# A change to a kernel

A Trainium2 kernel in raw Bass. Each change is traced through the code before it is run; then its result is given, and at the end why.

## The reference

~~~python
import numpy as np
import jax
import jax.numpy as jnp
def _softmax(x, axis=-1):
    return jax.nn.softmax(x, axis=axis)
def _gelu(x):
    return jax.nn.gelu(x, approximate=True)
def _silu(x):
    return jax.nn.silu(x)
def _sigmoid(x):
    return jax.nn.sigmoid(x)
def _layernorm(x, axis=-1, eps=1e-05):
    m = jnp.mean(x, axis=axis, keepdims=True)
    v = jnp.var(x, axis=axis, keepdims=True)
    return (x - m) / jnp.sqrt(v + eps)
def _scatter_add(tgt, idx, src, axis=0):
    return tgt.at[idx].add(src)
def _segment_sum(src, seg, n):
    return jax.ops.segment_sum(src, seg, n)
kernel_name = 'mk_adaln_d1_jaxref_r8_867e32'
def setup_inputs(seed: int=0):
    np.random.seed(seed)
    _w = jnp.asarray
    def _L0_attn_setup():
        import jax, jax.numpy as jnp
        import numpy as np
        import math
        D_MODEL = 128
        NUM_HEADS = 16
        D_K = D_MODEL // NUM_HEADS
        B, S = (2, 256)
        def _linear_weight(key, out_f, in_f):
            return jax.random.normal(key, (out_f, in_f), jnp.float32) * math.sqrt(2.0 / in_f)
        key = jax.random.key(seed)
        ks = jax.random.split(key, 5)
        x = jax.random.normal(ks[0], (B, S, D_MODEL), jnp.float32)
        return {'x': x, 'Wq': _linear_weight(ks[1], D_MODEL, D_MODEL), 'bq': jnp.zeros((D_MODEL,), jnp.float32), 'Wk': _linear_weight(ks[2], D_MODEL, D_MODEL), 'bk': jnp.zeros((D_MODEL,), jnp.float32), 'Wv': _linear_weight(ks[3], D_MODEL, D_MODEL), 'bv': jnp.zeros((D_MODEL,), jnp.float32), 'Wo': _linear_weight(ks[4], D_MODEL, D_MODEL), 'bo': jnp.zeros((D_MODEL,), jnp.float32)}
    _L0_attn_in = _L0_attn_setup()
    def _L0_ffn_setup():
        import jax, jax.numpy as jnp
        import numpy as np
        B, T, E = (2, 256, 128)
        NEXP, TOPK, INTER = (8, 2, 176)
        key = jax.random.key(seed)
        ks = jax.random.split(key, 5)
        s = 0.02
        return {'x': jax.random.normal(ks[0], (B, T, E), dtype=jnp.float32), 'gate_w': jax.random.normal(ks[1], (NEXP, E), dtype=jnp.float32) * s, 'wg': jax.random.normal(ks[2], (NEXP, INTER, E), dtype=jnp.float32) * s, 'wu': jax.random.normal(ks[3], (NEXP, INTER, E), dtype=jnp.float32) * s, 'wd': jax.random.normal(ks[4], (NEXP, E, INTER), dtype=jnp.float32) * s}
    _L0_ffn_in = _L0_ffn_setup()
    _L0_c = _w((lambda *s: np.random.randn(*s).astype(np.float32) * 0.05)(16, 128))
    _L0_wmod = _w((lambda *s: np.random.randn(*s).astype(np.float32) * 0.05)(128, 6 * 128) * 128 ** (-0.5))
    _d = {'L0_attn_x': _L0_attn_in['x'], 'L0_attn_Wq': _L0_attn_in['Wq'], 'L0_attn_bq': _L0_attn_in['bq'], 'L0_attn_Wk': _L0_attn_in['Wk'], 'L0_attn_bk': _L0_attn_in['bk'], 'L0_attn_Wv': _L0_attn_in['Wv'], 'L0_attn_bv': _L0_attn_in['bv'], 'L0_attn_Wo': _L0_attn_in['Wo'], 'L0_attn_bo': _L0_attn_in['bo'], 'L0_ffn_gate_w': _L0_ffn_in['gate_w'], 'L0_ffn_wg': _L0_ffn_in['wg'], 'L0_ffn_wu': _L0_ffn_in['wu'], 'L0_ffn_wd': _L0_ffn_in['wd'], 'L0_c': _L0_c, 'L0_wmod': _L0_wmod}
    _x0 = _d['L0_attn_x']
    _d['L0_attn_x'] = jax.random.normal(jax.random.fold_in(jax.random.key(seed), 1), (16, 512, 128), dtype=_x0.dtype)
    del _x0
    return _d
def reference(L0_attn_x, L0_attn_Wq, L0_attn_bq, L0_attn_Wk, L0_attn_bk, L0_attn_Wv, L0_attn_bv, L0_attn_Wo, L0_attn_bo, L0_ffn_gate_w, L0_ffn_wg, L0_ffn_wu, L0_ffn_wd, L0_c, L0_wmod):
    def _L0_attn_ref(x, Wq, bq, Wk, bk, Wv, bv, Wo, bo):
        import jax, jax.numpy as jnp
        import numpy as np
        import math
        D_MODEL = 128
        NUM_HEADS = 16
        D_K = D_MODEL // NUM_HEADS
        B, S = (2, 256)
        def _linear_weight(key, out_f, in_f):
            return jax.random.normal(key, (out_f, in_f), jnp.float32) * math.sqrt(2.0 / in_f)
        b, s, _ = x.shape
        q = jnp.einsum('bsd,ed->bse', x, Wq) + bq
        k = jnp.einsum('bsd,ed->bse', x, Wk) + bk
        v = jnp.einsum('bsd,ed->bse', x, Wv) + bv
        q = q.reshape(b, s, NUM_HEADS, D_K).transpose(0, 2, 1, 3)
        k = k.reshape(b, s, NUM_HEADS, D_K).transpose(0, 2, 1, 3)
        v = v.reshape(b, s, NUM_HEADS, D_K).transpose(0, 2, 1, 3)
        scores = jnp.einsum('bhqd,bhkd->bhqk', q, k) / math.sqrt(D_K)
        attn = jax.nn.softmax(scores, axis=-1)
        out = jnp.einsum('bhqk,bhkd->bhqd', attn, v)
        out = out.transpose(0, 2, 1, 3).reshape(b, s, D_MODEL)
        return jnp.einsum('bsd,ed->bse', out, Wo) + bo
    def _L0_ffn_ref(x, gate_w, wg, wu, wd):
        import jax, jax.numpy as jnp
        import numpy as np
        B, T, E = (2, 256, 128)
        NEXP, TOPK, INTER = (8, 2, 176)
        scores = jnp.einsum('btd,ed->bte', x, gate_w)
        topk_scores, topk_idx = jax.lax.top_k(scores, TOPK)
        topk_probs = jax.nn.softmax(topk_scores, axis=-1)
        onehot = jax.nn.one_hot(topk_idx, NEXP, dtype=x.dtype)
        gating = jnp.sum(onehot * topk_probs[..., None], axis=-2)
        g = jnp.einsum('btd,eid->btei', x, wg)
        u = jnp.einsum('btd,eid->btei', x, wu)
        h = jax.nn.silu(g) * u
        expert_out = jnp.einsum('btei,edi->bted', h, wd)
        y = jnp.sum(gating[..., None] * expert_out, axis=-2)
        return y
    x = L0_attn_x
    mod = (_silu(L0_c) @ L0_wmod).reshape(L0_c.shape[0], 6, 1, -1)
    sa, ca, ga, sb, cb, gb = (mod[:, 0], mod[:, 1], mod[:, 2], mod[:, 3], mod[:, 4], mod[:, 5])
    ga = (2 * (ga >= 0) - 1) * jnp.maximum(jnp.abs(ga), 0.25)
    gb = (2 * (gb >= 0) - 1) * jnp.maximum(jnp.abs(gb), 0.25)
    h = _layernorm(x, axis=-1) * (1 + ca) + sa
    x = x + ga * _L0_attn_ref(h, L0_attn_Wq, L0_attn_bq, L0_attn_Wk, L0_attn_bk, L0_attn_Wv, L0_attn_bv, L0_attn_Wo, L0_attn_bo)
    h = _layernorm(x, axis=-1) * (1 + cb) + sb
    x = x + gb * _L0_ffn_ref(h, L0_ffn_gate_w, L0_ffn_wg, L0_ffn_wu, L0_ffn_wd)
    return x
_drawn_inputs = setup_inputs
def setup_inputs(seed=0):
    import zlib
    import numpy as np
    out = dict(_drawn_inputs(seed))
    spreads = {'L0_attn_bq': (0.0, 0.687),
     'L0_attn_bk': (0.0, 0.8),
     'L0_attn_bv': (0.0, 0.1),
     'L0_attn_bo': (0.0, 0.327)}
    factors = {'L0_ffn_gate_w': 8.0, 'L0_ffn_wg': 8.0, 'L0_ffn_wu': 8.0, 'L0_ffn_wd': 8.0}
    for name, (base, spread) in spreads.items():
        noise = np.random.default_rng([zlib.crc32(name.encode()), seed]).standard_normal(out[name].shape)
        drawn = base * np.exp(spread * noise) if base else spread * noise
        out[name] = jnp.asarray(drawn.astype(out[name].dtype))
    for name, factor in factors.items():
        out[name] = (out[name] * factor).astype(out[name].dtype)
    return out
~~~

## The kernel

This version passes the check below. Parts that the changes do not touch are left out, as marked.

~~~python
import math
from contextlib import ExitStack
import concourse.bass as bass
import numpy as np
from concourse import mybir
F32 = mybir.dt.float32
BF16 = mybir.dt.bfloat16
ALU = mybir.AluOpType
ACT = mybir.ActivationFunctionType
AX = mybir.AxisListType
P = 128
NB, S, D = 16, 512, 128
NH, DK = 16, 8
NE, INTER = 8, 176
QT = S // P
NT = NB * QT
HID = NE * INTER
NC = HID // P
EPS = 1e-5
SCALE = 1.0 / math.sqrt(DK)
PAIRS = NH // 2
GROUP = 4
NG = NH // GROUP
NS = NB * NG
TERMS = 6
SIDE = 64
SHIFT = TERMS * DK
VW = 32
STACK_DMAS = 18
PRM = 16
RSTD, NMR, CA, SA, GA, GABO, CB, SB, GB = 0, 4, 8, 9, 10, 11, 12, 13, 14
ST_BANK, S_BANK, PV_BANK, MISC_BANK = 0, 3, 6, 7
TURN = 3
ROUTE_STEPS = 21
def lin(f, n, d):
    if d is None:
        return f(n)
    assert f(n + 4) - f(n + 2) == f(n + 2) - f(n)
    return d * (f(n + 2) - f(n)) + f(n)
def wait(eng, sem, f, n, d):
    v = lin(f, n, d)
    if not isinstance(v, int) or v > 0:
        eng.wait_ge(sem, v)
def batch_of(n, d):
    return n if d is None else d * 2 + n
def turn(i):
    last = NH * QT - 1
    before = i - TURN if i >= TURN else max(j for j in range(last + 1) if j % TURN == i % TURN) - last - 1
    return i % TURN, i - before
def misc_at(b, k):
    g, r = divmod(k, GROUP)
    s = NG * b + g
    if r == 0:
        step = ("shift", s + 1, NS)
    elif r == 1:
        step = ("o", s - 2, NS)
    else:
        step = {3: ("v", b + 1, NB), 6: ("oT", b - 1, NB), 7: ("y", b - 1, NB), 10: ("x1", b - 1, NB),
                11: ("hT", b + 2, NB), 14: ("q", b + 2, NB), 15: ("k", b + 2, NB)}.get(k)
    return step[:2] if step and 0 <= step[1] < step[2] else None
def misc_order():
    steps = [("hT", 0), ("q", 0), ("k", 0)]
    for b in range(-1, NB + 1):
        steps += [misc_at(b, k) for k in range(NH) if misc_at(b, k)]
    return {step: i for i, step in enumerate(steps)}
def misc2_at(n, c):
    step = {3: ("h", n + 1), 4: ("route", n + 1), 6: ("out", n - 1), 8: ("gates", n + 1)}.get(c)
    return step if step and 0 <= step[1] < NB else None
def misc2_order():
    steps = []
    for n in range(-1, NB + 1):
        steps += [misc2_at(n, c) for c in range(NC) if misc2_at(n, c)]
    return {step: i for i, step in enumerate(steps)}
def adaln_block(nc, x, Wq, bq, Wk, bk, Wv, bv, Wo, bo, gate_w, wg, wu, wd, c, wmod,
                ident_c, rows_c, rank_c, out):
    with ExitStack() as ctx:
        def sb(name, shape, dt=F32):
            return ctx.enter_context(nc.sbuf_tensor(name, shape, dt))
        def sem(name):
            return ctx.enter_context(nc.semaphore(name))
        q_parts_d = nc.dram_tensor("q_parts_d", [NB, 3, P, S], BF16, kind="Internal").ap()
        k_parts_d = nc.dram_tensor("k_parts_d", [NB, 3, P, S], BF16, kind="Internal").ap()
        prm_d = nc.dram_tensor("prm_d", [NB, P, PRM], F32, kind="Internal").ap()
        prm2_d = nc.dram_tensor("prm2_d", [NB, P, PRM], F32, kind="Internal").ap()
        x1_d = nc.dram_tensor("x1_d", [NB, S, D], F32, kind="Internal").ap()
        mv_d = nc.dram_tensor("mv_d", [NB, P, QT * 2], F32, kind="Internal").ap()
# ... lines 87 to 93 left out
        wqT, wkT, wvT, woT = (w_t[:, i, :] for i in range(4))
        bias = sb("bias", [P, 4])
# ... lines 96 to 113 left out
        x_all = probs[:, 0, :, :].rearrange("p a (t d) -> p (a t) d", d=D)
        ffn_nat = probs[:, 1, 0:3, 0:HID]
        ones_rows = probs[0:2, 1, 3, :].bitcast(BF16)
        q_st = [[sb(f"q_st{i}_{side}", [P, PAIRS, S], BF16) for side in range(2)] for i in range(2)]
        k_st = [sb(f"k_st{i}", [P, PAIRS, S], BF16) for i in range(2)]
        v_aug = [sb(f"v_aug{i}", [P, QT, NH, VW]) for i in range(2)]
        x_a = sb("x_a", [P, QT, D])
        prm_a = sb("prm_a", [P, PRM])
        x_n = sb("x_n", [P, QT, D])
        h_t = sb("h_t", [P, S])
        q32 = sb("q32", [P, S])
        k32 = sb("k32", [P, S])
        q_parts = sb("q_parts", [P, 3, S], BF16)
        k_parts = sb("k_parts", [P, 3, S], BF16)
        rest = sb("rest", [P, S])
        maxes = [sb(f"maxes{i}", [P, 2, 2, QT]) for i in range(2)]
        shift = [sb(f"shift{i}", [P, 2, 2, 2, QT], BF16) for i in range(2)]
        shift_t = [sb(f"shift_t{i}", [4 * 2 * QT, P], BF16) for i in range(2)]
        o_aug = [sb(f"o_aug{i}", [P, S]) for i in range(2)]
        o_rs = sb("o_rs", [P, QT, GROUP])
        o_n = sb("o_n", [P, QT, NH, DK])
        o_t = sb("o_t", [P, S])
        z = sb("z", [P, S])
        x_r = sb("x_r", [P, QT, D])
        prm_t = sb("prm_t", [P, PRM])
# ... lines 139 to 150 left out
        ps = ctx.enter_context(nc.psum_tensor("ps", [P, 8, S], F32))
        misc = ps[:, MISC_BANK, :]
        misc_bf = misc.bitcast(BF16)
        consts_loaded = sem("consts_loaded")
        x_all_loaded = [sem(f"x_all_loaded{i}") for i in range(4)]
        ffn_loaded = sem("ffn_loaded")
        c_ready = sem("c_ready")
        setup_filled = sem("setup_filled")
        setup_drained = sem("setup_drained")
        fills_done = sem("fills_done")
        ones_ready = sem("ones_ready")
        ones_stacked = sem("ones_stacked")
        zeros_ready = sem("zeros_ready")
        zeros_stacked = sem("zeros_stacked")
        dve_step = sem("dve_step")
        var_ready = sem("var_ready")
        rstd_ready = sem("rstd_ready")
        prm_ready = sem("prm_ready")
        prm_stored = sem("prm_stored")
        xa_loaded = sem("xa_loaded")
        xn_ready = sem("xn_ready")
        misc_filled = sem("misc_filled")
        misc_drained = sem("misc_drained")
        pool_step = sem("pool_step")
        split_ready = sem("split_ready")
        parts_stored = sem("parts_stored")
# ... lines 177 to 184 left out
        pv_ready = sem("pv_ready")
        pv_taken = sem("pv_taken")
# ... lines 187 to 213 left out
        at = misc_order()
        at2 = misc2_order()
        N_CONSTS = 14
        SETUP_W, SETUP_GC, SETUP_MOD, SETUP_FFN = 0, 1, 2, 3
        FFN_GROUPS = [(w, c0, min(4, NC - c0)) for w in range(3) for c0 in range(0, NC, 4)]
        N_SETUP = SETUP_FFN + len(FFN_GROUPS)
        FIRST, LOOP = 2, (NB - 4) // 2
        block = ctx.enter_context(nc.Block())
        @block.sync
        def _(sp):
            def load_const(dst, src):
                sp.dma_start(dst, src).then_inc(consts_loaded, 16)
# ... lines 226 to 262 left out
            def load_x_a(n, d):
                wait(sp, misc_drained, lambda n: at["hT", n - 1] + 1 if n else 0, n, d)
                b = batch_of(n, d)
                sp.dma_start(x_a[:, :, :], x[b].rearrange("(t p) d -> p t d", p=P)).then_inc(xa_loaded, 16)
                sp.dma_start(prm_a[:, :], prm_d[b]).then_inc(xa_loaded, 16)
            def load_x_r(n, d):
                wait(sp, misc_drained, lambda n: at["x1", n - 1] + 1 if n else 0, n, d)
                b = batch_of(n, d)
                sp.dma_start(x_r[:, :, :], x[b].rearrange("(t p) d -> p t d", p=P)).then_inc(xr_loaded, 16)
                sp.dma_start(prm_t[:, :], prm_d[b]).then_inc(xr_loaded, 16)
            def stack_shift(b, g, d):
                wait(sp, misc_drained, lambda b: at["shift", NG * b + g] + 1, b, d)
                for side in range(2):
                    for part in range(2):
                        row = SIDE * side + SHIFT + part
                        src = 2 * QT * (2 * side + part)
                        sp.dma_start(q_st[b % 2][side][row:row + 1, 2 * g:2 * g + 2, :],
                                     shift_t[g % 2][src:src + 2 * QT, :]).then_inc(shift_stacked, 16)
            def store_parts(n, d):
                b = batch_of(n, d)
                for i, (parts, dram) in enumerate(((q_parts, q_parts_d), (k_parts, k_parts_d))):
                    wait(sp, split_ready, lambda n: 2 * n + i + 1, n, d)
                    sp.dma_start(dram[b].rearrange("t r s -> r t s"), parts[:, :, :]).then_inc(parts_stored, 16)
            def load_stacks(n, d):
                b = batch_of(n, d)
                wait(sp, parts_stored, lambda n: 32 * (n + 1), n, d)
                if d is None and n <= 1:
                    sp.wait_ge(ones_stacked, 64)
                    sp.wait_ge(zeros_stacked, 128)
                for side in range(2):
                    lo, hi = SIDE * side, SIDE * (side + 1)
                    sp.dma_start(q_st[n % 2][side][lo + SHIFT:lo + SHIFT + 2, :, :],
                                 q_st[n % 2][1 - side][lo + SHIFT:lo + SHIFT + 2, :, :]).then_inc(stack_ready, 16)
                    for u in range(TERMS // 2):
                        dst = slice(lo + 2 * DK * u, lo + 2 * DK * (u + 1))
                        for st, dram, parts in ((q_st[n % 2][side], q_parts_d, ((0, 0), (1, 1), (0, 2))[u]),
                                                (k_st[n % 2], k_parts_d, ((1, 2), (1, 2), (0, 1))[u])):
                            first, second = parts
                            if first == second:
                                for t in range(2):
                                    sp.dma_start(st[lo + DK * (2 * u + t):lo + DK * (2 * u + t + 1), :, :],
                                                 dram[b, first, lo:hi, :].rearrange("(e j) s -> e j s", e=DK)
                                                 ).then_inc(stack_ready, 16)
                            else:
                                src = dram[b, first:second + 1:second - first, lo:hi, :]
                                sp.dma_start(st[dst, :, :].rearrange("p j s -> p (j s)"),
                                             src.rearrange("t (e j) s -> t e (j s)", e=DK)).then_inc(stack_ready, 16)
            def store_x1(n, d):
                wait(sp, stats_ready, lambda n: n + 1, n, d)
                b = batch_of(n, d)
                sp.dma_start(x1_d[b].rearrange("(t p) d -> p t d", p=P), x1_s[:, :, :]).then_inc(x1_stored, 16)
                sp.dma_start(mv_d[b], mv_b[:, :, :]).then_inc(x1_stored, 16)
            def batch(b, d=None):
                if b + 2 < NB:
                    load_x_a(b + 2, d)
                if 0 <= b < NB:
                    stack_shift(b, 1, d)
                if b + 1 < NB:
                    store_parts(b + 1, d)
                    load_stacks(b + 1, d)
                if 0 <= b - 1:
                    load_x_r(b - 1, d)
                if 0 <= b < NB:
                    stack_shift(b, 2, d)
                    stack_shift(b, 3, d)
                if 0 <= b - 1:
                    store_x1(b - 1, d)
                if b + 1 < NB:
                    stack_shift(b + 1, 0, d)
            load_x_a(0, None)
            for b in range(-1, FIRST):
                batch(b)
            with sp.Fori(0, LOOP) as d:
                batch(FIRST, d)
                batch(FIRST + 1, d)
            for b in range(FIRST + 2 * LOOP, NB + 1):
                batch(b)
            sp.wait_ge(x1_stored, 32 * NB)
            sp.dma_start(mv[:, :, :].rearrange("p (b t) k -> p b (t k)", b=NB), mv_d.rearrange("b p k -> p b k")
                         ).then_inc(mv_loaded, 16)
# ... lines 343 to 345 left out
            def load_x_b(n, d):
                wait(sp, misc2_drained, lambda n: at2["h", n - 1] + 1 if n else 0, n, d)
                b = batch_of(n, d)
                sp.dma_start(x_a[:, :, :], x1_d[b].rearrange("(t p) d -> p t d", p=P)).then_inc(xb_loaded, 16)
                sp.dma_start(prm_a[:, :], prm2_d[b]).then_inc(xb_loaded, 16)
            def load_x_z(n, d):
                wait(sp, misc2_drained, lambda n: at2["out", n - 1] + 1 if n else 0, n, d)
                b = batch_of(n, d)
                sp.dma_start(x_r[:, :, :], x1_d[b].rearrange("(t p) d -> p t d", p=P)).then_inc(z_loaded, 16)
                sp.dma_start(prm_t[:, :], prm2_d[b]).then_inc(z_loaded, 16)
            def store_out(n, d):
                wait(sp, misc2_drained, lambda n: at2["out", n] + 1, n, d)
                sp.dma_start(out[batch_of(n, d)].rearrange("(t p) d -> p t d", p=P), out_s[:, :, :]
                             ).then_inc(out_stored, 16)
            def ffn_block(n, d=None):
                if 0 <= n + 2 < NB:
                    load_x_b(n + 2, d)
                if 0 <= n - 1:
                    store_out(n - 1, d)
                if 0 <= n < NB:
                    load_x_z(n, d)
# ... lines 367 to 376 left out
        def _(pe):
            def setup_bank(i):
                if i >= 2:
                    pe.wait_ge(setup_drained, i - 1)
                return ps[:, i % 2, :]
            pe.wait_ge(consts_loaded, 16 * N_CONSTS)
            bank = setup_bank(SETUP_W)
            for i in range(4):
                mm = pe.transpose(bank[:, P * i:P * (i + 1)], w_nat[:, i, :], ident[:, :])
            mm.then_inc(setup_filled, 1)
            bank = setup_bank(SETUP_GC)
            pe.transpose(bank[:, 0:NE], gw_nat[:, :], ident[0:NE, 0:NE])
# ... lines 389 to 394 left out
            for i in range(6):
                mm = pe.matmul(bank[:, NB * i:NB * (i + 1)], wmod_s[:, D * i:D * (i + 1)], c_t[:, :],
                               start=True, stop=True)
            mm.then_inc(setup_filled, 1)
            pe.wait_ge(ffn_loaded, 48)
            for i, (w, c0, n) in enumerate(FFN_GROUPS):
                bank = setup_bank(SETUP_FFN + i)
                for m in range(n):
                    mm = pe.transpose(bank[:, P * m:P * (m + 1)], ffn_nat[:, w, P * (c0 + m):P * (c0 + m + 1)],
                                      ident[:, :])
                mm.then_inc(setup_filled, 1)
            pe.wait_ge(setup_drained, N_SETUP)
            pe.wait_ge(fills_done, 6)
            def misc_step(kind, n, g, d):
                key = (lambda n: (kind, NG * n + g)) if kind in ("shift", "o") else (lambda n: (kind, n))
                wait(pe, misc_drained, lambda n: at[key(n)], n, d)
                if kind == "hT":
                    wait(pe, xn_ready, lambda n: n + 1, n, d)
                    for t in range(QT):
                        mm = pe.transpose(misc[:, P * t:P * (t + 1)], x_n[:, t, :], ident[:, :])
                elif kind == "q":
                    mm = pe.matmul(misc, wqT, h_t[:, :], start=True, stop=True)
                elif kind == "k":
                    mm = pe.matmul(misc, wkT, h_t[:, :], start=True, stop=True)
                elif kind == "v":
                    for t in range(QT):
                        mm = pe.matmul(misc[:, P * t:P * (t + 1)], h_t[:, P * t:P * (t + 1)], wvT,
                                       start=True, stop=True)
                elif kind == "shift":
                    wait(pe, shift_ready, lambda n: NG * n + g + 1, n, d)
                    mm = pe.transpose(misc_bf[0:8 * QT, 0:P],
                                      shift[g % 2][:, :, :, :, :].rearrange("p a b c q -> p (a b c q)"), identb[:, :])
                elif kind == "o":
                    wait(pe, pv_taken, lambda n: NG * n + g + 1, n, d)
                    for t in range(QT):
                        mm = pe.transpose(misc[:, P * t:P * (t + 1)], o_aug[g % 2][:, P * t:P * (t + 1)], ident[:, :])
# ... lines 431 to 436 left out
                elif kind == "x1":
                    for t in range(QT):
                        mm = pe.transpose(misc[:, P * t:P * (t + 1)], z[:, P * t:P * (t + 1)], ident[:, :])
                mm.then_inc(misc_filled, 1)
            def batch(b, d=None):
                for k in range(NH):
                    g, hh = divmod(k, GROUP)
                    s = NG * b + g
                    exps, looks = 0 <= s < NS, 0 <= s + 2 < NS
                    side, j = hh % 2, 2 * g + hh // 2
                    hs, gs, bs = hh ^ 1, (g + 2) % NG, b + (g + 2) // NG
                    side_s, js = hs % 2, 2 * gs + hs // 2
                    for t in range(QT):
                        if exps:
                            if hh == 0 and t == 0:
                                wait(pe, shift_stacked, lambda b: 64 * (NG * b + g + 1), b, d)
                            bank, ago = turn(QT * k + t)
                            wait(pe, exps_done, lambda b: QT * (NH * b + k) + t + 1 - ago, b, d)
                            pe.matmul(ps[:, ST_BANK + bank, :], k_st[b % 2][:, j, P * t:P * (t + 1)],
                                      q_st[b % 2][side][:, j, :], start=True, stop=True).then_inc(st_ready, 1)
                        if looks:
                            if k == 8 and t == 0:
                                wait(pe, stack_ready, lambda b: 16 * STACK_DMAS * (b + 2), b, d)
                            bank, ago = turn(QT * (GROUP * gs + hh) + t)
                            wait(pe, maxes_done, lambda b: 16 * (NG * b + g + 2) + 4 * hh + t + 1 - ago, b, d)
                            pe.matmul(ps[:, S_BANK + bank, :], q_st[bs % 2][side_s][:, js, P * t:P * (t + 1)],
                                      k_st[bs % 2][:, js, :], start=True, stop=True).then_inc(scores_ready, 1)
                    if 0 <= s - 1 < NS:
                        gp, bp = (g - 1) % NG, b + (g - 1) // NG
                        if hh == 0:
                            wait(pe, exps_done, lambda b: 16 * (NG * b + g), b, d)
                            wait(pe, pv_taken, lambda b: NG * b + g - 1, b, d)
                            if gp == 0:
                                wait(pe, misc_drained, lambda b: at["v", b] + 1, b, d)
                        for i in range(GROUP):
                            mm = pe.matmul(ps[VW * i:VW * (i + 1), PV_BANK, :], v_aug[bp % 2][:, hh, GROUP * gp + i, :],
                                           probs[:, gp % 2, i, S * hh:S * (hh + 1)], start=(hh == 0), stop=(hh == QT - 1))
                        if hh == QT - 1:
                            mm.then_inc(pv_ready, 1)
                    step = misc_at(b, k)
                    if step:
                        kind, n = step
                        if kind in ("shift", "o"):
                            misc_step(kind, n // NG, n % NG, d)
                        else:
                            misc_step(kind, n, 0, d)
# ... lines 483 to 543 left out
        def _(act):
# ... lines 545 to 550 left out
            for i in range(2):
                act.copy(w_t[:, i, :].rearrange("p (h e j) -> p j h e", h=2, e=DK),
                         bank[:, P * i:P * (i + 1)].rearrange("p (j h e) -> p j h e", h=2, e=DK))
            act.copy(w_t[:, 2:4, :].rearrange("p a d -> p (a d)"), bank[:, 2 * P:4 * P]).then_inc(setup_drained, 1)
            act.wait_ge(setup_filled, SETUP_GC + 1)
            bank = ps[:, SETUP_GC % 2, :]
            act.copy(gw_t[:, :], bank[:, 0:NE])
            act.copy(bias[:, 2:4], bank[:, 34:36])
            act.copy(bias[:, 0:2], bank[:, 36:38])
            act.copy(c_t[:, :], bank[:, NE:NE + NB]).then_inc(setup_drained, 1)
            act.wait_ge(setup_filled, SETUP_MOD + 1)
            act.copy(mod[:, :, :].rearrange("p a b -> p (a b)"), ps[:, SETUP_MOD % 2, 0:6 * NB]).then_inc(setup_drained, 1)
            for i, (w, c0, n) in enumerate(FFN_GROUPS):
                act.wait_ge(setup_filled, SETUP_FFN + i + 1)
                act.copy((wg_t, wu_t, wd_t)[w][:, c0:c0 + n, :].rearrange("p k d -> p (k d)"),
                         ps[:, (SETUP_FFN + i) % 2, 0:P * n]).then_inc(setup_drained, 1)
            act.wait_ge(var_ready, 1)
            act.activation(rs4[:, 2, :], rs4[:, 1, :], ACT.Sqrt).then_inc(rstd_ready, 1)
            def normalise(n, d, loaded, filled, key, where, ready):
                wait(act, loaded, lambda n: 32 * (n + 1), n, d)
                wait(act, filled, lambda n: where[key, n - 1] + 1 if n else 0, n, d)
                for t in range(QT):
                    ins = act.activation(x_n[:, t, :], x_a[:, t, :], ACT.Identity,
                                         scale=prm_a[:, RSTD + t:RSTD + t + 1], bias=prm_a[:, NMR + t:NMR + t + 1])
                ins.then_inc(ready, 1)
            def misc_drain(kind, n, d):
                wait(act, misc_filled, lambda n: at[kind, n] + 1, n, d)
                if kind == "hT":
                    ins = act.activation(h_t[:, :], misc, ACT.Identity, scale=prm_a[:, CA:CA + 1], bias=prm_a[:, SA:SA + 1])
                elif kind in ("q", "k"):
                    full, high, col = (q32, q_parts[:, 0, :], 0) if kind == "q" else (k32, k_parts[:, 1, :], 1)
                    wait(act, parts_stored, lambda n: 32 * n, n, d)
                    act.activation(full[:, :], misc, ACT.Identity, bias=bias[:, col:col + 1])
                    ins = act.activation(high, misc, ACT.Identity, bias=bias[:, col:col + 1])
                elif kind == "v":
                    wait(act, pv_ready, lambda n: NG * (n - 1), n, d)
                    ins = act.copy(v_aug[n % 2][:, :, :, 0:DK], misc.rearrange("p (t h e) -> p t h e", t=QT, e=DK))
                elif kind == "oT":
                    ins = act.activation(o_t[:, :], misc, ACT.Identity, bias=bias[:, 2:3])
                elif kind == "y":
                    wait(act, xr_loaded, lambda n: 32 * (n + 1), n, d)
                    ins = act.activation(z[:, :], misc, ACT.Identity, scale=prm_t[:, GA:GA + 1], bias=prm_t[:, GABO:GABO + 1])
                ins.then_inc(misc_drained, 1)
            def batch(b, d=None):
                for k in range(NH):
                    g, hh = divmod(k, GROUP)
                    s = NG * b + g
                    if hh == 0 and 0 <= s - 2 < NS:
                        wait(act, pv_ready, lambda b: NG * b + g - 1, b, d)
                        if s - 4 >= 0:
                            wait(act, misc_filled, lambda b: at["o", NG * b + g - 4] + 1, b, d)
                        act.copy(o_aug[g % 2][:, :], ps[:, PV_BANK, :]).then_inc(pv_taken, 1)
                    if 0 <= s < NS:
                        for t in range(QT):
                            wait(act, st_ready, lambda b: QT * (NH * b + k) + t + 1, b, d)
                            act.activation(probs[:, g % 2, hh, S * t:S * (t + 1)], ps[:, ST_BANK + turn(QT * k + t)[0], :],
                                           ACT.Exp, scale=SCALE).then_inc(exps_done, 1)
                    if k == 8 and b + 2 < NB:
                        normalise(b + 2, d, xa_loaded, misc_filled, "hT", at, xn_ready)
                    step = misc_at(b, k)
                    if step and step[0] in ("hT", "q", "k", "v", "oT", "y"):
                        misc_drain(*step, d)
            normalise(0, None, xa_loaded, misc_filled, "hT", at, xn_ready)
            misc_drain("hT", 0, None)
            misc_drain("q", 0, None)
            misc_drain("k", 0, None)
            for b in range(-1, FIRST):
# ... lines 618 to 625 left out
            def ffn_block(n, d=None):
                for ch in range(NC):
                    if 0 <= n < NB:
                        par = (n + ch) % 2
                        wait(act, g_ready, lambda n: NC * n + ch + 1, n, d)
                        wait(act, su_done, lambda n: NC * n + ch - 1, n, d)
                        act.activation(silu[par], ps[:, par, :], ACT.Silu).then_inc(silu_done, 1)
                    if ch == 1 and 0 <= n + 1 < NB:
                        normalise(n + 1, d, xb_loaded, misc2_filled, "h", at2, xn2_ready)
# ... lines 635 to 645 left out
                    if ch == 6 and 0 <= n + 1 < NB:
                        wait(act, margin_ready, lambda n: n + 2, n, d)
                        act.activation(top[:, 5, :], top[:, 4, :], ACT.Tanh, scale=0.5).then_inc(tanh_ready, 1)
            for n in range(-1, FIRST):
                ffn_block(n)
# ... lines 651 to 656 left out
        def _(dve):
            steps = [0]
            def settled(ins):
                steps[0] += 1
                ins.then_inc(dve_step, 1)
                dve.wait_ge(dve_step, steps[0])
            def moments_to_rstd(asked, answered):
                settled(dve.tensor_scalar(rs4[:, 0, :], mv[:, :, 1], EPS, None, ALU.add))
                dve.reciprocal(rs4[:, 1, :], rs4[:, 0, :]).then_inc(asked, 1)
                dve.wait_ge(answered, 1)
                settled(dve.tensor_tensor(rs4[:, 3, :], rs4[:, 2, :], rs4[:, 2, :], ALU.mult))
                settled(dve.tensor_tensor(rs4[:, 3, :], rs4[:, 3, :], rs4[:, 0, :], ALU.mult))
                settled(dve.tensor_scalar(rs4[:, 3, :], rs4[:, 3, :], -0.5, 1.5, ALU.mult, ALU.add))
                rstd = prm[:, :, RSTD:RSTD + QT]
                settled(dve.tensor_tensor(rstd, rs4[:, 2, :].rearrange("p (b t) -> p b t", t=QT),
                                          rs4[:, 3, :].rearrange("p (b t) -> p b t", t=QT), ALU.mult))
                settled(dve.scalar_tensor_tensor(prm[:, :, NMR:NMR + QT], mv[:, :, 0].rearrange("p (b t) -> p b t", t=QT),
                                                 -1.0, rstd, ALU.mult, ALU.mult))
# ... lines 675 to 695 left out
            settled(dve.tensor_tensor(prm[:, :, GB], sign[:, 1, :], size[:, 1, :], ALU.mult))
            dve.tensor_scalar(prm[:, :, GABO], prm[:, :, GA], bias[:, 3:4], None, ALU.mult).then_inc(prm_ready, 1)
            def misc_drain(kind, n, g, d):
                key = (lambda n: (kind, NG * n + g)) if kind in ("shift", "o") else (lambda n: (kind, n))
                if kind == "shift":
                    wait(dve, misc_filled, lambda n: at[key(n)] + 1, n, d)
                    wait(dve, shift_stacked, lambda n: 64 * (NG * n + g - 1), n, d)
                    dve.tensor_copy(shift_t[g % 2][:, :], misc_bf[0:8 * QT, 0:P]).then_inc(misc_drained, 1)
                elif kind == "o":
                    wait(dve, misc_filled, lambda n: at[key(n)] + 1, n, d)
                    v = misc.rearrange("p (t i e) -> p t i e", t=QT, i=GROUP)
                    dve.reciprocal(o_rs[:, :, :], v[:, :, :, DK]).then_inc(o_rs_ready, 1)
                    wait(dve, o_rs_ready, lambda n: NG * n + g + 1, n, d)
                    dve.tensor_tensor(o_n[:, :, GROUP * g:GROUP * (g + 1), :], v[:, :, :, 0:DK],
                                      o_rs[:, :, :].unsqueeze(3).to_broadcast([P, QT, GROUP, DK]), ALU.mult
                                      ).then_inc(misc_drained, 1)
                elif kind == "x1":
                    wait(dve, misc_filled, lambda n: at[key(n)] + 1, n, d)
                    wait(dve, xr_loaded, lambda n: 32 * (n + 1), n, d)
                    wait(dve, x1_stored, lambda n: 32 * n, n, d)
                    dve.tensor_tensor(x1_s[:, :, :].rearrange("p t d -> p (t d)"), misc,
                                      x_r[:, :, :].rearrange("p t d -> p (t d)"), ALU.add).then_inc(misc_drained, 1)
                    wait(dve, misc_drained, lambda n: at[key(n)] + 1, n, d)
                    for t in range(QT):
                        ins = dve.bn_stats(st_b[:, t, :], x1_s[:, t, :])
                    ins.then_inc(x1_stats, 1)
            def batch(b, d=None):
                for k in range(NH):
                    g, hh = divmod(k, GROUP)
                    s = NG * b + g
                    if k == 12 and 0 <= b - 1:
                        wait(dve, x1_stats, lambda b: b, b, d)
                    if 0 <= s + 2 < NS:
                        hs = hh ^ 1
                        for t in range(QT):
                            wait(dve, scores_ready, lambda b: 16 * (NG * b + g + 2) + 4 * hh + t + 1, b, d)
                            bank = turn(QT * (GROUP * ((g + 2) % NG) + hh) + t)[0]
                            dve.tensor_reduce(maxes[g % 2][:, hs % 2, hs // 2, t:t + 1], ps[:, S_BANK + bank, :],
                                              AX.X, ALU.max).then_inc(maxes_done, 1)
                        if hh == GROUP - 1:
                            wait(dve, maxes_done, lambda b: 16 * (NG * b + g + 3), b, d)
                            if s >= 0:
                                wait(dve, misc_filled, lambda b: at["shift", NG * b + g] + 1, b, d)
                            m = maxes[g % 2][:, :, :, :].rearrange("p a c q -> p a (c q)")
                            high, low = (shift[g % 2][:, :, i, :, :].rearrange("p a c q -> p a (c q)") for i in range(2))
                            dve.tensor_scalar(high, m, -1.0, None, ALU.mult).then_inc(shift_high, 1)
                            wait(dve, shift_high, lambda b: NG * b + g + 3, b, d)
                            dve.scalar_tensor_tensor(low, m, -1.0, high, ALU.mult, ALU.subtract).then_inc(shift_ready, 1)
                    if k == 12 and 0 <= b - 1:
                        for t in range(QT):
                            ins = dve.bn_aggr(mv_b[:, t, :], st_b[:, t, :])
                        ins.then_inc(stats_ready, 1)
                    step = misc_at(b, k)
                    if step and step[0] in ("shift", "o"):
                        misc_drain(step[0], step[1] // NG, step[1] % NG, d)
                    elif step and step[0] == "x1":
                        misc_drain(step[0], step[1], 0, d)
            for b in range(-1, FIRST):
# ... lines 754 to 763 left out
            def router(n, d):
                done = [0]
                def step(ins):
                    done[0] += 1
                    i = done[0]
                    ins.then_inc(route_step, 1)
                    wait(dve, route_step, lambda n: ROUTE_STEPS * n + i, n, d)
                def wide(v):
                    return top[:, v, :].unsqueeze(2).to_broadcast([P, QT, NE])
# ... lines 773 to 795 left out
            def ffn_block(n, d=None):
                for ch in range(NC):
                    if 0 <= n < NB:
                        par = (n + ch) % 2
                        wait(dve, silu_done, lambda n: NC * n + ch + 1, n, d)
                        wait(dve, u_ready, lambda n: NC * n + ch + 1, n, d)
                        dve.tensor_tensor(su[par], silu[par], ps[:, 2 + par, :], ALU.mult).then_inc(su_done, 1)
                        wait(dve, su_done, lambda n: NC * n + ch + 1, n, d)
                        wait(dve, gate_ready, lambda n: NC * n + ch + 1, n, d)
                        before = {0: 1, 1: 1, 2: 4}.get(ch, 2)
                        wait(dve, down_done, lambda n: NC * n + ch - before, n, d)
                        dve.tensor_tensor(hid[ch % 3], su[par], ps[:, 4, :], ALU.mult).then_inc(hid_ready, 1)
                    if ch == 4 and 0 <= n + 1 < NB:
                        wait(dve, misc2_filled, lambda n: at2["route", n + 1] + 1, n, d)
# ... lines 810 to 823 left out
                ffn_block(n)
            with dve.Fori(0, LOOP) as d:
                ffn_block(FIRST, d)
                ffn_block(FIRST + 1, d)
            for n in range(FIRST + 2 * LOOP, NB + 1):
                ffn_block(n)
        @block.gpsimd
        def _(pool):
            pool.memset(ones_rows, 1.0).then_inc(ones_ready, 1)
            for i in range(2):
                for side in range(2):
                    pool.memset(q_st[i][side][SIDE * (1 - side):SIDE * (2 - side), :, :], 0.0).then_inc(zeros_ready, 1)
                    pool.wait_ge(zeros_ready, 2 * i + side + 1)
            for i in range(2):
                pool.memset(v_aug[i][:, :, :, DK + 1:VW], 0.0).then_inc(fills_done, 1)
                pool.memset(v_aug[i][:, :, :, DK:DK + 1], 1.0).then_inc(fills_done, 1)
            pool.wait_ge(consts_loaded, 16 * N_CONSTS)
            pool.tensor_copy(identb[:, :], ident[:, :]).then_inc(fills_done, 1)
            pool.tensor_copy(rows[:, :, :], rows_f[:, :, :]).then_inc(fills_done, 1)
            def split(kind, n, d):
                i = 0 if kind == "q" else 1
                full, parts, high, mid, low = (q32, q_parts, 0, 1, 2) if kind == "q" else (k32, k_parts, 1, 2, 0)
                wait(pool, misc_drained, lambda n: at[kind, n] + 1, n, d)
                pool.tensor_tensor(parts[:, mid, :], full[:, :], parts[:, high, :], ALU.subtract).then_inc(pool_step, 1)
                wait(pool, split_ready, lambda n: 2 * n + i, n, d)
                pool.tensor_tensor(rest[:, :], full[:, :], parts[:, high, :], ALU.subtract).then_inc(pool_step, 1)
                wait(pool, pool_step, lambda n: 4 * n + 2 * i + 2, n, d)
                pool.tensor_tensor(parts[:, low, :], rest[:, :], parts[:, mid, :], ALU.subtract).then_inc(split_ready, 1)
            def batch(b, d=None):
                if b + 1 < NB:
                    split("q", b + 1, d)
                    split("k", b + 1, d)
            for b in range(-1, FIRST):
                batch(b)
            with pool.Fori(0, LOOP) as d:
                batch(FIRST, d)
                batch(FIRST + 1, d)
            for b in range(FIRST + 2 * LOOP, NB + 1):
                batch(b)
_INS = ["L0_attn_x", "L0_attn_Wq", "L0_attn_bq", "L0_attn_Wk", "L0_attn_bk", "L0_attn_Wv", "L0_attn_bv",
        "L0_attn_Wo", "L0_attn_bo", "L0_ffn_gate_w", "L0_ffn_wg", "L0_ffn_wu", "L0_ffn_wd", "L0_c", "L0_wmod"]
def shape_constants():
    ident = np.eye(P, dtype=np.float32)
    unit_expert = np.arange(HID) // INTER
    rows = (unit_expert[None, :] == np.arange(3 * NE)[:, None] % NE).reshape(3 * NE, NC, P)
    rank = np.broadcast_to(np.arange(NE, 0, -1, dtype=np.float32), (P, QT, NE))
    return {"ident_c": ident, "rows_c": rows.astype(np.float32), "rank_c": np.ascontiguousarray(rank)}
def kernel(**inputs):
    import concourse.bacc as bacc
    from concourse.bass_utils import run_bass_kernel_spmd
    nc = bacc.Bacc("TRN2", target_bir_lowering=False, num_devices=1)
    arrays = {name: np.ascontiguousarray(inputs[name]) for name in _INS}
    arrays.update(shape_constants())
    args = [nc.dram_tensor(name, a.shape, mybir.dt.from_np(a.dtype), kind="ExternalInput").ap()
            for name, a in arrays.items()]
    args.append(nc.dram_tensor("out", (NB, S, D), F32, kind="ExternalOutput").ap())
    adaln_block(nc, *args)
    result = run_bass_kernel_spmd(nc, [arrays], core_ids=[0])
    return result.results[0]["out"]
~~~

## The check

Each version is built for the chip and then run in the instruction-level simulator with its race detector on. The run must end, and the outputs must be finite and agree with the reference within bounds. A version can fail by a data race, a semaphore race, a deadlock, NaN or inf, wrong values, a read of memory that it has not written, or a refusal by the build. The simulator fills memory that was never written with NaN and refuses most reads of bytes that still belong to an earlier tile.

## Change 1, to the kernel above

~~~diff
--- before.py
+++ after.py
@@ -55,8 +55,8 @@
     elif r == 1:
         step = ("o", s - 2, NS)
     else:
-        step = {3: ("v", b + 1, NB), 6: ("oT", b - 1, NB), 7: ("y", b - 1, NB), 10: ("x1", b - 1, NB),
-                11: ("hT", b + 2, NB), 14: ("q", b + 2, NB), 15: ("k", b + 2, NB)}.get(k)
+        step = {2: ("hT", b + 2, NB), 3: ("v", b + 1, NB), 6: ("oT", b - 1, NB), 7: ("q", b + 2, NB),
+                10: ("k", b + 2, NB), 11: ("y", b - 1, NB), 14: ("x1", b - 1, NB)}.get(k)
     return step[:2] if step and 0 <= step[1] < step[2] else None
 def misc_order():
     steps = [("hT", 0), ("q", 0), ("k", 0)]
@@ -120,12 +120,13 @@
         x_a = sb("x_a", [P, QT, D])
         prm_a = sb("prm_a", [P, PRM])
         x_n = sb("x_n", [P, QT, D])
-        h_t = sb("h_t", [P, S])
+        h_t = [sb(f"h_t{i}", [P, S]) for i in range(2)]
         q32 = sb("q32", [P, S])
         k32 = sb("k32", [P, S])
         q_parts = sb("q_parts", [P, 3, S], BF16)
         k_parts = sb("k_parts", [P, 3, S], BF16)
         rest = sb("rest", [P, S])
+        one = sb("one", [P, 1])
         maxes = [sb(f"maxes{i}", [P, 2, 2, QT]) for i in range(2)]
         shift = [sb(f"shift{i}", [P, 2, 2, 2, QT], BF16) for i in range(2)]
         shift_t = [sb(f"shift_t{i}", [4 * 2 * QT, P], BF16) for i in range(2)]
@@ -159,6 +160,7 @@
         setup_drained = sem("setup_drained")
         fills_done = sem("fills_done")
         ones_ready = sem("ones_ready")
+        one_ready = sem("one_ready")
         ones_stacked = sem("ones_stacked")
         zeros_ready = sem("zeros_ready")
         zeros_stacked = sem("zeros_stacked")
@@ -318,18 +320,20 @@
                 if 0 <= b < NB:
                     stack_shift(b, 1, d)
                 if b + 1 < NB:
-                    store_parts(b + 1, d)
                     load_stacks(b + 1, d)
                 if 0 <= b - 1:
                     load_x_r(b - 1, d)
                 if 0 <= b < NB:
                     stack_shift(b, 2, d)
                     stack_shift(b, 3, d)
+                if b + 2 < NB:
+                    store_parts(b + 2, d)
                 if 0 <= b - 1:
                     store_x1(b - 1, d)
                 if b + 1 < NB:
                     stack_shift(b + 1, 0, d)
             load_x_a(0, None)
+            store_parts(0, None)
             for b in range(-1, FIRST):
                 batch(b)
             with sp.Fori(0, LOOP) as d:
@@ -413,12 +417,12 @@
                     for t in range(QT):
                         mm = pe.transpose(misc[:, P * t:P * (t + 1)], x_n[:, t, :], ident[:, :])
                 elif kind == "q":
-                    mm = pe.matmul(misc, wqT, h_t[:, :], start=True, stop=True)
+                    mm = pe.matmul(misc, wqT, h_t[n % 2][:, :], start=True, stop=True)
                 elif kind == "k":
-                    mm = pe.matmul(misc, wkT, h_t[:, :], start=True, stop=True)
+                    mm = pe.matmul(misc, wkT, h_t[n % 2][:, :], start=True, stop=True)
                 elif kind == "v":
                     for t in range(QT):
-                        mm = pe.matmul(misc[:, P * t:P * (t + 1)], h_t[:, P * t:P * (t + 1)], wvT,
+                        mm = pe.matmul(misc[:, P * t:P * (t + 1)], h_t[n % 2][:, P * t:P * (t + 1)], wvT,
                                        start=True, stop=True)
                 elif kind == "shift":
                     wait(pe, shift_ready, lambda n: NG * n + g + 1, n, d)
@@ -576,12 +580,11 @@
             def misc_drain(kind, n, d):
                 wait(act, misc_filled, lambda n: at[kind, n] + 1, n, d)
                 if kind == "hT":
-                    ins = act.activation(h_t[:, :], misc, ACT.Identity, scale=prm_a[:, CA:CA + 1], bias=prm_a[:, SA:SA + 1])
+                    ins = act.activation(h_t[n % 2][:, :], misc, ACT.Identity, scale=prm_a[:, CA:CA + 1], bias=prm_a[:, SA:SA + 1])
                 elif kind in ("q", "k"):
-                    full, high, col = (q32, q_parts[:, 0, :], 0) if kind == "q" else (k32, k_parts[:, 1, :], 1)
-                    wait(act, parts_stored, lambda n: 32 * n, n, d)
-                    act.activation(full[:, :], misc, ACT.Identity, bias=bias[:, col:col + 1])
-                    ins = act.activation(high, misc, ACT.Identity, bias=bias[:, col:col + 1])
+                    full, i = (q32, 0) if kind == "q" else (k32, 1)
+                    wait(act, split_ready, lambda n: 2 * (n - 1) + i + 1, n, d)
+                    ins = act.activation(full[:, :], misc, ACT.Identity, bias=bias[:, i:i + 1])
                 elif kind == "v":
                     wait(act, pv_ready, lambda n: NG * (n - 1), n, d)
                     ins = act.copy(v_aug[n % 2][:, :, :, 0:DK], misc.rearrange("p (t h e) -> p t h e", t=QT, e=DK))
@@ -595,17 +598,17 @@
                 for k in range(NH):
                     g, hh = divmod(k, GROUP)
                     s = NG * b + g
-                    if hh == 0 and 0 <= s - 2 < NS:
-                        wait(act, pv_ready, lambda b: NG * b + g - 1, b, d)
-                        if s - 4 >= 0:
-                            wait(act, misc_filled, lambda b: at["o", NG * b + g - 4] + 1, b, d)
-                        act.copy(o_aug[g % 2][:, :], ps[:, PV_BANK, :]).then_inc(pv_taken, 1)
-                    if 0 <= s < NS:
-                        for t in range(QT):
+                    for t in range(QT):
+                        if hh == 0 and t == 2 and 0 <= s - 2 < NS:
+                            wait(act, pv_ready, lambda b: NG * b + g - 1, b, d)
+                            if s - 4 >= 0:
+                                wait(act, misc_filled, lambda b: at["o", NG * b + g - 4] + 1, b, d)
+                            act.copy(o_aug[g % 2][:, :], ps[:, PV_BANK, :]).then_inc(pv_taken, 1)
+                        if 0 <= s < NS:
                             wait(act, st_ready, lambda b: QT * (NH * b + k) + t + 1, b, d)
                             act.activation(probs[:, g % 2, hh, S * t:S * (t + 1)], ps[:, ST_BANK + turn(QT * k + t)[0], :],
                                            ACT.Exp, scale=SCALE).then_inc(exps_done, 1)
-                    if k == 8 and b + 2 < NB:
+                    if k == 0 and b + 2 < NB:
                         normalise(b + 2, d, xa_loaded, misc_filled, "hT", at, xn_ready)
                     step = misc_at(b, k)
                     if step and step[0] in ("hT", "q", "k", "v", "oT", "y"):
@@ -723,7 +726,7 @@
                 for k in range(NH):
                     g, hh = divmod(k, GROUP)
                     s = NG * b + g
-                    if k == 12 and 0 <= b - 1:
+                    if k == NH - 1 and 0 <= b - 1:
                         wait(dve, x1_stats, lambda b: b, b, d)
                     if 0 <= s + 2 < NS:
                         hs = hh ^ 1
@@ -741,7 +744,7 @@
                             dve.tensor_scalar(high, m, -1.0, None, ALU.mult).then_inc(shift_high, 1)
                             wait(dve, shift_high, lambda b: NG * b + g + 3, b, d)
                             dve.scalar_tensor_tensor(low, m, -1.0, high, ALU.mult, ALU.subtract).then_inc(shift_ready, 1)
-                    if k == 12 and 0 <= b - 1:
+                    if k == NH - 1 and 0 <= b - 1:
                         for t in range(QT):
                             ins = dve.bn_aggr(mv_b[:, t, :], st_b[:, t, :])
                         ins.then_inc(stats_ready, 1)
@@ -830,6 +833,8 @@
         @block.gpsimd
         def _(pool):
             pool.memset(ones_rows, 1.0).then_inc(ones_ready, 1)
+            pool.memset(one[:, :], 1.0).then_inc(one_ready, 1)
+            pool.wait_ge(one_ready, 1)
             for i in range(2):
                 for side in range(2):
                     pool.memset(q_st[i][side][SIDE * (1 - side):SIDE * (2 - side), :, :], 0.0).then_inc(zeros_ready, 1)
@@ -844,15 +849,20 @@
                 i = 0 if kind == "q" else 1
                 full, parts, high, mid, low = (q32, q_parts, 0, 1, 2) if kind == "q" else (k32, k_parts, 1, 2, 0)
                 wait(pool, misc_drained, lambda n: at[kind, n] + 1, n, d)
+                wait(pool, parts_stored, lambda n: 32 * n, n, d)
+                pool.tensor_tensor(parts[:, high, :], full[:, :], one[:, :].to_broadcast([P, S]), ALU.mult).then_inc(pool_step, 1)
+                wait(pool, pool_step, lambda n: 6 * n + 3 * i + 1, n, d)
                 pool.tensor_tensor(parts[:, mid, :], full[:, :], parts[:, high, :], ALU.subtract).then_inc(pool_step, 1)
                 wait(pool, split_ready, lambda n: 2 * n + i, n, d)
                 pool.tensor_tensor(rest[:, :], full[:, :], parts[:, high, :], ALU.subtract).then_inc(pool_step, 1)
-                wait(pool, pool_step, lambda n: 4 * n + 2 * i + 2, n, d)
+                wait(pool, pool_step, lambda n: 6 * n + 3 * i + 3, n, d)
                 pool.tensor_tensor(parts[:, low, :], rest[:, :], parts[:, mid, :], ALU.subtract).then_inc(split_ready, 1)
             def batch(b, d=None):
-                if b + 1 < NB:
-                    split("q", b + 1, d)
-                    split("k", b + 1, d)
+                if b + 2 < NB:
+                    split("q", b + 2, d)
+                    split("k", b + 2, d)
+            split("q", 0, None)
+            split("k", 0, None)
             for b in range(-1, FIRST):
                 batch(b)
             with pool.Fori(0, LOOP) as d:
~~~

### Trace

1. Hunks in order.
   - `misc_at`: hT moves to k=2, q to 7, k to 10, y to 11, x1 to 14; this reorders bank 7 and the `at` counts.
   - `h_t` becomes two buffers. `one` [P,1] and `one_ready` are new.
   - SP: `store_parts(0)` is issued before the loop, then `store_parts(b + 2)` after `stack_shift(b,3)`; `load_stacks(b + 1)` stands without a store before it.
   - PE: q, k and v read `h_t[n % 2]`.
   - ACT: hT writes `h_t[n % 2]`. The q/k drain writes only `q32`/`k32`, with a wait on `split_ready` in place of `parts_stored`.
   - ACT: the `o_aug` copy moves from before the exps to t==2. `normalise(b + 2)` moves from k=8 to k=0.
   - DVE: the `x1_stats` wait and `bn_aggr` move from k=12 to k=15.
   - Pool: memset of `one`; split gains the high part, a `parts_stored` wait and three `pool_step` increments, and runs one batch earlier.

2. Bank 7 order. Batch -1 gives hT1, v0, q1, k1, shift0. A full batch b is shift 4b+1, o 4b-2, hT b+2, v b+1, shift 4b+2, o 4b-1, oT b-1, q b+2, shift 4b+3, o 4b, k b+2, y b-1, shift 4b+4, o 4b+1, x1 b-1. `lin` needs equal spacing. Batch 0 is short, but batches 1 to 13 all hold 15 steps. The earliest loop reference at b=2 is in batch 1 (`at["hT",3]`, `at["x1",0]`, `at["v",2]`), and the loop ends at b=13, which still has hT15. The spacing is 30 per trip. Every PE step waits `misc_drained` at its own index, so the bank stays serial.

3. `h_t`. hT b+2 overwrites the buffer of batch b. Its last reader is v b, at k=3 of batch b-1; the ACT has drained v b itself before it reaches that hT. q and k of b+2 come at k=7 and 10 with the right parity; v b+1 reads the buffer that hT b+1 wrote in batch b-1. Loop trips add 2, so parity is fixed. Lines of phase two are left out; no printed line there names `h_t`.

4. `normalise` at k=0. It waits `xa_loaded` 32*(b+3). SP issues `load_x_a(b+2)` at the head of batch b, right after `stack_shift(b,0)`, and that load waits only for hT b+1 drained (batch b-1, k=2). For b=-1: 64 increments, from loads 0 and 1; load 1 waits hT0 drained. `x_n` is guarded by `misc_filled` of hT b+1, and PE hT waits `xn_ready`. `prm_a` is read by the hT drain before the next load is released.

5. Could early exps overwrite `probs` still read by PV? Exps of group s, hh=0, t=0 and 1 now run before the `pv_ready` wait, into `probs[:, g%2, 0, 0:2S]`, which PV of s-2 reads. PV of s-2 is issued in k=4g-4 to 4g-1. The first exp waits `st_ready` 4*(16b+k)+1, raised by a PE matmul issued after all of those. The Trainium skill's TensorE page states that MATMULs start and complete in program order, so that count implies the PV reads are over.

6. Could the same move deadlock? PE PV at hh==0 waits `pv_taken` 4b+g-1, after issuing its four scores. The fourth score needs only the exp of t=0; ACT does t=0, t=1, then the copy, whose `pv_ready` came at the preceding k. At b=16 with no exps, the copy for s-2=62 and 63 still fires at t==2. `pv_taken` then serves o at k=1 and 5.

7. Removing `store_parts(b+1)` before `load_stacks(b+1)` removes the `split_ready` waits there. Formerly k b+1 sat at k=15 of batch b-1, which protected `q_st`/`k_st[(b+1)%2]` from that batch's last reads. Now k b+1 is at k=10, so that protection is gone from this route. What else orders it? Just before, `stack_shift(b, 1, d)` waits `misc_drained` for shift 4b+1, a transpose issued at k=0 of batch b, after every score matmul of batch b-1. The matmuls of k=15 there that raise `scores_ready` use bs=b, the other buffer. For b=-1 nothing older reads the stacks, and b=0 writes the unused second pair. The rewritten shift rows are also ordered: PE had waited `shift_stacked` for batch b-1.

8. Counts for `load_stacks(b+1)`: it waits `parts_stored` 32*(b+2). Stores 0 to b+1 are issued earlier, and store b+2 is issued later, so no other increment can fill the count. For b=-1 only store 0 has been issued: 32. `stack_ready` remains 18 DMAs per batch, and PE at k=8 waits 288*(b+2).

9. SP blocking. `store_parts(b+2)` waits for k b+2 split, at k=10 of batch b. PE reaches k=10 needing only `stack_shift(b,3)` and earlier, because shifts are awaited only at hh==0. `store_x1(b-1)` waits `stats_ready` b, now at k=15; `stack_shift(b+1,0)` follows and is first needed at k=0 of batch b+1. DVE at k=15 needs scores that use stacks b+1, already loaded. Shift 4b+4's drain wants 64*(4b+3), groups through (b,2), issued before the blocking store. No cycle appears; the queue only waits longer.

10. Split counts. n=0 q: `pool_step` high 1, mid 2, rest 3; waits 1 and 3. k: 4, 5, 6; waits 4 and 6. n=1 q: 7 and 9. These match 6n+3i+1 and +3. `rest` is released by `split_ready` 2n+i. Rewriting `q_parts` waits `parts_stored` 32n, both stores of n-1; store n cannot start before that split.

11. `q32` reuse: ACT's q drain waits `split_ready` 2(n-1)+1, and the low operation that raises it waited for the three previous Pool operations. For n=0 the values are -1 and 0, skipped; n=1 gives 1 and 2. split(1) needs store 0, issued before batch -1.

12. `one`: Pool writes it and waits `one_ready` before use. The multiply has fp32 SBUF inputs and a bf16 SBUF output, with no PSUM operand; a factor of 1.0 leaves the rounded high part. The `to_broadcast` form already serves DVE operands. Growth is about 2 KiB; the total cannot be formed.

13. Tail steps. oT at k=6 follows o 4b-1 at k=5; `o_n` is rewritten by o 4b at k=9, after oT filled. y at k=11 finds `o_t` drained and `xr_loaded` 32b; x1 at k=14 reads `z`. `bn_stats` at k=14 raises `x1_stats` to b, awaited at k=15. `mv_b` is protected by x1's `x1_stored` 32n wait. At b=16, x1 15 and its `bn_aggr` still run, giving `x1_stored` 512.

14. Weighing. The riskiest new access is `load_stacks(b+1)` without its old wait; `stack_shift(b, 1, d)` before it closes the race. The early exps rest on PE completion order through `st_ready`. No printed line yields a cycle or an unordered pair; the residue is in unseen phase-two lines. The version is expected to pass.

Verdict before the run: it passes the check (chance of passing: 84 in 100).

### Result

The version passed the check.

## Why change 1 passed

A near version gave wrong values:

~~~text
output 0 (16, 512, 128): relative error 1.787e-01 (under 2e-2 is asked for); farthest at (10, 250, 83): -2.8671162128448486 for 0.8679580688476562
~~~

From that version to this one:

~~~diff
--- before.py
+++ after.py
@@ -56,6 +56,6 @@
         step = ("o", s - 2, NS)
     else:
-        step = {2: ("hT", b + 2, NB), 3: ("v", b + 1, NB), 6: ("q", b + 2, NB), 7: ("k", b + 2, NB),
-                10: ("oT", b - 1, NB), 11: ("y", b - 1, NB), 14: ("x1", b - 1, NB)}.get(k)
+        step = {2: ("hT", b + 2, NB), 3: ("v", b + 1, NB), 6: ("oT", b - 1, NB), 7: ("q", b + 2, NB),
+                10: ("k", b + 2, NB), 11: ("y", b - 1, NB), 14: ("x1", b - 1, NB)}.get(k)
     return step[:2] if step and 0 <= step[1] < step[2] else None
 def misc_order():
@@ -326,8 +326,7 @@
                 if 0 <= b < NB:
                     stack_shift(b, 2, d)
+                    stack_shift(b, 3, d)
                 if b + 2 < NB:
                     store_parts(b + 2, d)
-                if 0 <= b < NB:
-                    stack_shift(b, 3, d)
                 if 0 <= b - 1:
                     store_x1(b - 1, d)
~~~

The near version broke the life of `o_n`, which holds one batch's 16 heads and has a single copy. `misc_at` runs o for group 4b-2 at k=1, 4b-1 at k=5, 4b at k=9 and 4b+1 at k=13. Group 4b is the first of batch b, and its drain writes `o_n[:, :, 0:4, :]`. The step `("oT", b - 1, NB)` must therefore fall between k=5 and k=9. This version has it at k=6, as the passing kernel did.

The rule comes from the code. PE waits `misc_drained` at each step's own index, so oT follows the drain of o 4b-1, and o 4b follows the drain of oT.

The near version put oT at k=10. The same chain then put the drain of o 4b before oT, so heads 0 to 3 of batch b-1 were replaced by those of batch b. Every access was still ordered, which fits a report of wrong finite values (relative error 1.787e-01, farthest in batch 10) and no race. At b=16 no o 64 exists, so batch 15 should escape; the message does not show this.

The same lines also move q and k of batch b+2, from k=6 and 7 to k=7 and 10; both places come after hT b+2 at k=2, so no value changes. The remaining lines move `stack_shift(b, 3, d)` across `store_parts(b + 2, d)`. In the near version that DMA group waited behind the store, which changes no value.

On a chip. No chip run of this version is shown, and a pass in the simulator leaves that open.

The trace in hindsight. The forecast was right. Step 13 holds the deciding fact: "`o_n` is rewritten by o 4b at k=9, after oT filled". One detail of step 1 is false: `split` does not gain three `pool_step` increments, it goes from two to three. Step 9 is loose where it names `stack_shift(b,3)` for k=10: the last group PE has awaited by then is (b,2), at k=8, and (b,3) is first awaited at k=12. Neither touches the forecast. Recounted: 15 bank-7 steps in a full batch and 30 per trip, 18 stack DMAs, `pool_step` waits 1, 3, 4, 6, 7, 9, and `x1_stored` 512. Step 13 rested on left-out lines for the PE reads of `o_n` and `o_t`. Step 14 gave the riskiest place to `load_stacks(b+1)` rather than to the k=5 to k=9 window. The pass settles the open doubt about phase-two lines naming `h_t`, and about cycles in the reordered SP queue, for the simulator only.

To carry over. When a step is moved in a serialised schedule, find for each single-copy buffer it reads the last write it needs and the first write of the next batch, and check that the new place lies between them; a serial chain removes races but keeps a wrong order.
